# A change to a kernel

A Trainium2 kernel in raw Bass. Each change is traced through the code before it is run; then its result is given, and at the end why.

## The inputs

From the reference program:

~~~python
kernel_name = 'mk_decoder_postln_d1_seqx_r4_5ae26f'
~~~

The reference program's inputs, by name, type and shape:

~~~text
x: float32 [16, 112, 256]
ctx_768: float32 [16, 375, 192]
L0_attn_Wq: float32 [256, 256]
L0_attn_Wk: float32 [256, 64]
L0_attn_Wv: float32 [256, 64]
L0_attn_Wo: float32 [256, 256]
L0_xattn_Wq: float32 [256, 1024]
L0_xattn_Wk: float32 [192, 1024]
L0_xattn_Wv: float32 [192, 1024]
L0_xattn_Wout: float32 [1024, 256]
L0_xattn_bout: float32 [256]
L0_ffn_W1: float32 [1024, 256]
L0_ffn_b1: float32 [1024]
L0_ffn_W2: float32 [256, 1024]
L0_ffn_b2: float32 [256]
~~~

## The kernel

This version passes the check below. Parts that the changes do not touch are left out, as marked.

~~~python
from contextlib import ExitStack
import concourse.bass as bass
from concourse import mybir
F32 = mybir.dt.float32
F16 = mybir.dt.float16
ALU = mybir.AluOpType
ACT = mybir.ActivationFunctionType
AX = mybir.AxisListType
P = 128
NB, T, D = 16, 112, 256
NT = NB * T
NH_S, NG, DH_S = 16, 4, 16
# ... lines 13 to 15 left out
NKEY = NB * SC
NH, DH = 8, 128
INNER = NH * DH
# ... lines 19 to 21 left out
NKT = -(-NKEY // P)
LAST_KEYS = NKEY - (NKT - 1) * P
NKP = NKT * P
GT = 4
NGRP = -(-NKT // GT)
QB = 256
NQB = NT // QB
QT = QB // P
KC = GT * P
QC = 448
NQC = NT // QC
VW = 2 * DH + 1
OW = DH + 1
SIM_SCALE = 1.5 * DH ** -0.5
LIFT = 5.545177444479562 / SIM_SCALE
WA_Q, WA_K, WA_V = 0, NJ * P, NJ * P + P
WA_N = WA_V + NG * DH_S
CH = 1000
W12 = D * FF // P
WP = W12 // 4
# ... lines 42 to 50 stand in the diff
        SBUF = nc.sbuf_usable_end // 32 * 32 - base
        top.enter_context(nc.sbuf_tensor("slab", [P, SBUF // 4], F32))
        def at(off, name, shape, dt):
            return nc.alloc_sbuf_tensor_at(name, shape, dt, offset=base + off)
        def sem(name):
            return top.enter_context(nc.semaphore(name))
        def credit(eng, s, n):
# ... lines 58 to 73 stand in the diff
        ident = at(14336, "ident", [P, P], F32)
        ident16 = at(14848, "ident16", [P, P], F16)
        stats = at(15104, "stats", [T, NB, 6], F32)
        meanvar = at(15488, "meanvar", [T, NB, 2], F32)
        rstd = at(15616, "rstd", [T, NB], F32)
        b1s = at(15680, "b1s", [P, FF // P], F32)
        ctx_hi, ctx_lo, ctx_s = [at(CTX + i * NKP * 2, n, [P, NKP], F16)
                                 for i, n in enumerate(("ctx_hi", "ctx_lo", "ctx_s"))]
        w32 = at(CTX, "w32", [P, 2 * W12], F32)
# ... lines 83 to 95 stand in the diff
        res2 = at(KREG, "res2", [T, NB, D], F32)
        o_part = o_dram[:, 0:NH * OW]
# ... lines 98 to 103 stand in the diff
            n = [0]
            def run(ins):
                n[0] += 1
                ins.then_inc(s, 1)
                eng.wait_ge(s, n[0])
            return run
        class LayerNorm:
            def __init__(self, tag, first_bank, resid, norm_buf):
                self.bank, self.resid, self.norm_buf = first_bank, resid, norm_buf
                self.agg, self.sq, self.n, self.t, self.hi, self.lo, self.cp = [
                    sem(tag + n) for n in ("agg", "sqrt", "norm", "tr", "hi", "lo", "copy")]
# ... lines 115 to 125 left out
            def normalise(self, v, b, r):
                v.wait_ge(self.cp, b + 1)
                v.wait_ge(self.t, b + 1)
                v.tensor_scalar(self.norm_buf[r], self.resid[:, b, :], meanvar[:, b, 0:1],
                                rstd[:, bass.ds(b, 1)], ALU.subtract, ALU.mult).then_inc(self.n, 1)
# ... lines 131 to 133 left out
            def transpose(self, pe, b, r):
                pe.wait_ge(self.n, b + 1)
                pe.wait_ge(self.lo, b + 1)
# ... lines 137 to 140 left out
            def high(self, a, b, r):
                a.wait_ge(self.t, b + 3)
                a.activation(yT_hi[:, :, bass.ds(b * T, T)],
                             psum[:, self.bank + r, 0:2 * T].rearrange("p (k t) -> p k t", k=2),
                             ACT.Copy).then_inc(self.hi, 1)
            def low(self, v, b, r):
                v.wait_ge(self.hi, b + 1)
                v.tensor_tensor(yT_lo[:, :, bass.ds(b * T, T)],
                                psum[:, self.bank + r, 0:2 * T].rearrange("p (k t) -> p k t", k=2),
                                yT_hi[:, :, bass.ds(b * T, T)], ALU.subtract).then_inc(self.lo, 1)
# ... lines 151 to 171 left out
        s_x, s_wa, s_wo, s_res = sem("a_x"), sem("a_wa"), sem("a_wo"), sem("a_res")
        s_xh, s_xs = sem("a_xh"), sem("a_xs")
        s_stage = [sem(f"a_stage{r}") for r in range(2)]
        s_staged = sem("a_staged")
        s_const, s_g, s_prep, s_split = sem("a_const"), sem("a_g"), sem("a_prep"), sem("a_split")
        s_pj, s_ph, s_pl = sem("a_pj"), sem("a_ph"), sem("a_pl")
        (s_s, s_mx, s_sub, s_exp, s_T, s_ptc, s_av, s_rd, s_nrm, s_at, s_atc, s_wop, s_add, s_bn) = [
            sem("a_" + n) for n in ("s", "mx", "sub", "exp", "T", "ptc", "av", "rd", "nrm", "at",
                                    "atc", "wop", "add", "bn")]
        def halves(n, src):
            return [(lambda st: st[:, 0, 0:n], src[0:P]), (lambda st: st[0:64, 1, 0:n], src[P:CD]),
                    (lambda st: st[64:P, 1, 0:n], src[P:CD])]
        tasks = [[(lambda st: st[:, :, 0:INNER], Wq.rearrange("(k p) n -> p k n", p=P))],
                 halves(INNER, Wk), halves(INNER, Wv)]
        tasks += [halves(CH, ctxT[:, c * CH:(c + 1) * CH]) for c in range(NKEY // CH)]
        with nc.Block() as block:
            @block.sync
            def _(sp):
                sp.dma_start(x32[:, :, :], xT.rearrange("(k p) t -> p k t", p=P)).then_inc(s_x, 16)
                sp.dma_start(wa32[:, :, :], WA.rearrange("(k p) n -> p k n", p=P)).then_inc(s_wa, 16)
                sp.dma_start(wo32[:, :, :], Wo.rearrange("(k p) n -> p k n", p=P)).then_inc(s_wo, 16)
                sp.dma_start(res[:, :, :], x.rearrange("(b t) d -> t b d", t=T)).then_inc(s_res, 16)
                sp.dma_start(bout_b[:, :], bout.unsqueeze(0).broadcast_to([T, D])).then_inc(s_bias, 16)
                sp.dma_start(b1s[:, :], b1).then_inc(s_bias, 16)
                for i, task in enumerate(tasks):
                    if i >= 2:
# ... lines 198 to 203 stand in the diff
                run(g.memset(ident[:, :], 0.0))
                g.affine_select(out=ident[:, :], in_=ident[:, :], compare_op=ALU.not_equal, fill=1.0,
                                base=0, pattern=[[-1, P]], channel_multiplier=1).then_inc(s_const, 1)
                g.wait_ge(s_const, 1)
                run(g.tensor_copy(ident16[:, :], ident[:, :]))
# ... lines 209 to 216 stand in the diff
                    loaded[i % 2] += 16 * len(task)
                    g.wait_ge(s_stage[i % 2], loaded[i % 2])
# ... lines 219 to 233 stand in the diff
                        hi, lo, s = [t[:, c0:c0 + CH] for t in (ctx_hi, ctx_lo, ctx_s)]
                        run(g.tensor_copy(hi, st[:, 0, 0:CH]))
                        run(g.tensor_tensor(lo, st[:, 0, 0:CH], hi, ALU.subtract))
                        run(g.tensor_copy(s, st[:, 1, 0:CH]))
                        s_low = ctx_s[64:P, c0:c0 + CH]
                        run(g.tensor_tensor(s_low, st[64:P, 1, 0:CH], s_low, ALU.subtract))
                    if i == 3:
                        for t in (ctx_hi, ctx_lo, ctx_s):
                            run(g.tensor_copy(t[:, NKEY:NKP], t[:, 0:NKP - NKEY]))
                    g.sem_inc(s_staged, 1)
            @block.tensor
            def _(pe):
                pe.wait_ge(s_split, 2)
                with pe.Fori(0, NQC) as c:
                    cols = bass.ds(c * QC, QC)
# ... lines 249 to 268 left out
                def scores(b, r):
                    u = b * 2 + r
                    pe.wait_ge(s_sub, u + 1)
                    tok = bass.ds(b * T, T)
                    for jj in range(2):
                        j = 2 * r + jj
                        for n, (q, k) in enumerate(((q_hi, kb_hi), (q_hi, kb_lo), (q_lo, kb_hi))):
                            mm = pe.matmul(psum[0:T, j, 0:NG * T].rearrange("p (g t) -> p g t", g=NG),
                                           lhsT=q[:, j, tok], rhs=k[:, :, tok],
                                           start=(n == 0), stop=(n == 2))
                    mm.then_inc(s_s, 1)
# ... lines 280 to 335 left out
            def _(a):
                a.wait_ge(s_wa, 16)
                a.activation(wa_hi[:, :, :], wa32[:, :, :], ACT.Copy, scale=WSCALE).then_inc(s_split, 1)
                with a.Fori(0, NQC) as c:
                    cols = bass.ds(c * QC, QC)
# ... lines 341 to 383 left out
            def _(v):
                v.memset(kb_hi[:, :, :].bitcast(F32), 0.0).then_inc(s_prep, 1)
                def split_x(c):
                    cols = slice(c * QC, (c + 1) * QC)
                    v.tensor_copy(yT_hi[:, :, cols], x32[:, :, cols]).then_inc(s_xh, 1)
                    v.wait_ge(s_xh, c + 1)
                    v.tensor_tensor(yT_lo[:, :, cols], x32[:, :, cols], yT_hi[:, :, cols],
                                    ALU.subtract).then_inc(s_xs, 1)
# ... lines 392 to 394 left out
                v.scalar_tensor_tensor(wa_lo[:, :, :], wa32[:, :, :], WSCALE, wa_hi[:, :, :],
                                       ALU.mult, ALU.subtract).then_inc(s_split, 1)
# ... lines 397 to 400 left out
                with v.Fori(0, NQC) as c:
                    cols = bass.ds(c * QC, QC)
                    for j in range(NJ):
                        v.wait_ge(s_ph, c * 8 + j + 1)
                        v.scalar_tensor_tensor(q_lo[:, j, cols], psum[:, j, 0:QC], 1 / WSCALE,
                                               q_hi[:, j, cols], ALU.mult, ALU.subtract).then_inc(s_pl, 1)
                    for g in range(NG):
                        rows32 = slice(g * DPAD, (g + 1) * DPAD)
                        v.wait_ge(s_ph, c * 8 + NJ + g + 1)
                        v.scalar_tensor_tensor(kb_lo[rows32, g, cols], psum[rows32, NJ, 0:QC], 1 / WSCALE,
                                               kb_hi[rows32, g, cols], ALU.mult,
                                               ALU.subtract).then_inc(s_pl, 1)
# ... lines 413 to 416 left out
                def shift(b, r):
# ... lines 418 to 424 left out
                    for c in range(2):
                        ins = v.tensor_tensor(
# ... lines 427 to 429 left out
                    ins.then_inc(s_sub, 1)
                def normalise(b, r):
# ... lines 432 to 438 left out
                    for jj in range(2):
                        ins = v.tensor_tensor(
                            heads[:, 2 * r + jj, :, :], av[:, 4 * jj:4 * jj + 4, 0:DH_S],
                            rden[:, 4 * jj:4 * jj + 4].unsqueeze(2).broadcast_to([T, 4, DH_S]), ALU.mult)
                    ins.then_inc(s_nrm, 1)
# ... lines 444 to 465 left out
                batch(0, first=True)
                with v.Fori(1, NB - 1) as b:
                    batch(b)
                batch(NB - 1, last=True)
                normalise(NB - 1, 1)
# ... lines 471 to 477 stand in the diff
        e_hi = [at(EREG + i * 2048, f"e_hi{i}", [P, GT * QB], F16) for i in range(NEH)]
        e_lo = [at(EREG + (NEH + i) * 2048, f"e_lo{i}", [P, GT * QB], F16) for i in range(NEL)]
# ... lines 480 to 487 stand in the diff
                                     for i, n in enumerate(("scale", "above_of", "below_of"))]
        o_buf = at(SMALL + 160, "o_buf", [P, QT, OW], F32)
        (s_qk, s_kept, s_max, s_sub, s_hi, s_exp, s_cast, s_lo, s_av, s_fold2, s_fold, s_bc, s_ohi, s_oev, s_od,
         s_init) = [
            sem("b_" + n) for n in ("qk", "kept", "max", "sub", "hi", "exp", "cast", "lo", "av", "fold2", "fold",
                                    "bc", "ohi", "oev", "od", "init")]
        s_side, s_half, s_free = sem("b_side"), sem("b_half"), sem("b_free")
        s_w, s_abs, s_t, s_tern = sem("b_w"), sem("b_abs"), sem("b_t"), sem("b_ternary")
        s_wh, s_wl = sem("b_wout_hi"), sem("b_wout_lo")
        ln = LayerNorm("ln1_", 0, res, [t[0:T, :] for t in rows])
        st_full, st_hi, st_free = sem("st_full"), sem("st_hi"), sem("st_free")
        ST_BANKS = 6
        side16 = psum[:, 7, 0:QB // 2].bitcast(F16)
        def tiles_of(s):
            return NKT % GT if s == LAST_S else GT
        def cols_of(s):
# ... lines 504 to 509 stand in the diff
                return ("v", s - 8, 0) if s >= 8 else None
            if s == MAX_S + 1:
                return ("t", 0, h) if n + 1 < NBLK else None
            if s == 10:
# ... lines 514 to 532 stand in the diff
        def start(eng, task, norm_first, norm_second):
            for c in range(4):
                for half in range(2):
                    for r in range(2):
                        norm_first(c * 4 + 2 * half + r, r)
                    for x in range(2 - half):
                        task(c * 3 + 2 * half + x)
                    for r in range(2):
                        norm_second(c * 4 + 2 * half + r, r)
            for n in range(2):
                task(NGRP + n)
# ... lines 544 to 620 stand in the diff
                    pe.wait_ge(s_free, number)
                    for t in range(QT):
                        mm = pe.transpose(side16[:, t * P:(t + 1) * P], fold[:, t * P:(t + 1) * P], ident16[:, :])
                    mm.then_inc(s_side, 1)
                def spread(n, n_at, number):
                    pe.wait_ge(s_free, number + 1)
                    if n >= 0:
                        pe.wait_ge(s_sub, n_at * NGRP + NGRP)
# ... lines 629 to 631 left out
                                       start=True, stop=True)
                    mm.then_inc(s_bc, 1)
                def step(n, s, past=0):
                    n_at = n + past * NQB
                    number = side_number(n, s) + past * HEAD_SIDES
# ... lines 637 to 654 stand in the diff
                        transposes(n_at, number)
                def blocks(first, last, past=0):
                    for n in range(first, last):
                        for s in range(NGRP):
                            step(n, s, past)
# ... lines 660 to 666 stand in the diff
                with pe.Fori(0, NH // 2 - 2) as pairs:
                    blocks(2 * NQB, 4 * NQB, pairs * 2)
                blocks((NH - 2) * NQB, NBLK - 1)
                for s in range(NGRP):
                    step(NBLK - 1, s)
                    if s == 6:
                        pe.wait_ge(s_free, side_number(NBLK, 0))
# ... lines 674 to 677 left out
            def _(a):
                def keep_scores(f):
                    s = f % NGRP
                    a.wait_ge(s_qk, f + 1)
                    if f >= SLOTS:
                        a.wait_ge(s_lo, f - SLOTS + 1)
# ... lines 684 to 689 left out
                def exp_half(f):
                    n = cols_of(f % NGRP)
                    a.wait_ge(s_sub, f + 1)
                    if f >= NEH:
                        a.wait_ge(s_av, f - NEH + 1)
                    a.activation(e_hi[f % NEH][:, 0:n], ring[:, f % SLOTS, 0:n], ACT.Exp,
                                 scale=SIM_SCALE).then_inc(s_hi, 1)
                def exp_full(f):
                    slot = ring[:, f % SLOTS, 0:cols_of(f % NGRP)]
                    a.wait_ge(s_sub, f + 1)
                    if f % 2 == 0:
# ... lines 701 to 707 stand in the diff
                    elif what == "k":
                        cols = slice(index * KC, index * KC + tiles_of(index) * P)
# ... lines 710 to 716 stand in the diff
                    a.wait_ge(s_av, n * NGRP + NGRP)
                    if n > 0:
                        a.wait_ge(s_od, n * 16)
                    a.activation(o_buf[:, :, :], psum[:, 4:6, 0:OW], ACT.Copy).then_inc(s_ohi, 1)
                def start_task(number):
                    what, index = START[number]
                    a.wait_ge(st_full, number + 1)
                    bank = 2 + number % ST_BANKS
                    if what == "q":
                        dst, src = q_hi[:, index, :], psum[:, bank, 0:QB]
                    else:
                        n = tiles_of(index) * P
                        dst, src = k_hi[:, index * KC:index * KC + n], psum[:, bank, 0:n]
                    a.activation(dst, src, ACT.Copy, scale=1 / WSCALE).then_inc(st_hi, 1)
                ln.roots(a)
                start(a, start_task, lambda b, r: None, lambda b, r: ln.high(a, b, r))
                number = 0
                for f, n, s in steps():
# ... lines 735 to 743 left out
                    task = side_of(n, s)
# ... lines 745 to 750 left out
                    if n == NBLK - 1 and s < 4:
                        if s == 0:
                            a.wait_ge(s_wout, 16)
                        part = slice(2 * s, 2 * s + 2)
                        a.activation(wout_hi[:, part, :], wout32[:, part, :], ACT.Copy,
                                     scale=WSCALE).then_inc(s_wh, 1)
                store_output(NBLK - 1)
            @block.vector
            def _(v):
                def low_part(dst_hi, dst_lo, src):
                    return v.scalar_tensor_tensor(dst_lo, src, 1 / WSCALE, dst_hi, ALU.mult, ALU.subtract)
                def running_max(f):
                    s = f % NGRP
                    n = cols_of(s)
                    v.wait_ge(s_kept, f + 1)
                    if s == 0:
                        if f:
                            v.wait_ge(s_fold, f // NGRP)
                        ins = v.tensor_copy(run_max[:, :], pair(f))
                    else:
                        v.wait_ge(s_max, f)
                        ins = v.tensor_tensor(run_max[:, 0:n], pair(f)[:, 0:n], run_max[:, 0:n], ALU.max)
# ... lines 773 to 782 stand in the diff
                                    ALU.max).then_inc(s_free, 1)
                def subtract(f):
                    n, s = f // NGRP, f % NGRP
                    t = tiles_of(s)
                    slot = ring[:, f % SLOTS, 0:t * QB].rearrange("p (i q) -> p i q", i=t)
                    v.wait_ge(s_bc, n + 1)
                    v.scalar_tensor_tensor(slot, slot, LIFT, psum[:, 6, 0:QB].unsqueeze(1).broadcast_to([P, t, QB]),
                                           ALU.add, ALU.subtract).then_inc(s_sub, 1)
                def add_low(n):
                    v.wait_ge(s_ohi, n + 1)
# ... lines 793 to 799 stand in the diff
                    elif what == "k":
                        cols = slice(index * KC, index * KC + tiles_of(index) * P)
# ... lines 802 to 809 stand in the diff
                    what, index = START[number]
                    v.wait_ge(st_hi, number + 1)
                    bank = 2 + number % ST_BANKS
                    if what == "q":
                        ins = low_part(q_hi[:, index, :], q_lo[:, index, :], psum[:, bank, 0:QB])
                    else:
                        n = tiles_of(index) * P
                        cols = slice(index * KC, index * KC + n)
                        ins = low_part(k_hi[:, cols], k_lo[:, cols], psum[:, bank, 0:n])
                    ins.then_inc(st_free, 1)
# ... lines 820 to 832 left out
                def ternary(piece):
                    cols, of = slice(piece * WP, (piece + 1) * WP), slice(piece // 4, piece // 4 + 1)
                    if piece:
                        v.wait_ge(s_tern, 2 * piece)
                    v.tensor_scalar(below[:, :], w32[:, cols], below_of[:, of], None,
                                    ALU.is_lt).then_inc(s_tern, 1)
                    v.wait_ge(s_tern, 2 * piece + 1)
                    v.scalar_tensor_tensor(w12t[:, cols], w32[:, cols], above_of[:, of], below[:, :],
                                           ALU.is_gt, ALU.subtract).then_inc(s_tern, 1)
                def low_wout(part):
                    v.wait_ge(s_wh, part + 1)
                    of = slice(2 * part, 2 * part + 2)
                    v.scalar_tensor_tensor(wout_lo[:, of, :], wout32[:, of, :], WSCALE, wout_hi[:, of, :],
# ... lines 846 to 854 stand in the diff
                    if s != MAX_S + 2 and 0 <= ready < NF_ALL:
                        subtract(ready)
                    if s == 0 and n > 0:
                        add_low(n - 1)
                    if f + LEAD < NF_ALL:
                        running_max(f + LEAD)
                    if s == MAX_S + 2 and 0 <= ready < NF_ALL:
                        subtract(ready)
                    task = side_of(n, s)
                    if task is not None:
                        if task[0] == "t":
                            rows_max(number)
# ... lines 867 to 869 left out
                        number += 1
                    if s == MAX_S and n + 1 < NBLK:
# ... lines 872 to 874 left out
                    if n == NBLK - 2 and s >= 8:
                        weight_sum(s - 8)
                    if n == NBLK - 1:
# ... lines 878 to 880 left out
                        elif s == 6:
                            v.wait_ge(s_side, number + 1)
# ... lines 883 to 886 left out
                add_low(NBLK - 1)
            @block.gpsimd
            def _(g):
                credit(g, ln.cp, 2)
                g.wait_ge(s_bias, 32)
# ... lines 892 to 897 stand in the diff
                    slot = ring[:, f % SLOTS, 0:n]
                    g.wait_ge(s_exp, f + 1)
                    if f >= NEL:
                        g.wait_ge(s_av, f - NEL + 1)
                    if f % 2:
                        casts += 1
                        g.tensor_copy(e_hi[f % NEH][:, 0:n], slot).then_inc(s_cast, 1)
                        g.wait_ge(s_cast, casts)
                    g.tensor_tensor(e_lo[f % NEL][:, 0:n], slot, e_hi[f % NEH][:, 0:n],
                                    ALU.subtract).then_inc(s_lo, 1)
            @block.sync
            def _(sp):
                sp.wait_ge(ln.cp, NB + 2)
                sp.dma_start(res_dram.rearrange("(b t) d -> t b d", t=T), res[:, :, :]).then_inc(s_keep, 16)
                def store(h, qb):
                    sp.wait_ge(s_oev, h * NQB + qb + 1)
                    sp.dma_start(o_part[qb * QB:(qb + 1) * QB, h * OW:(h + 1) * OW].rearrange(
                        "(t p) w -> p t w", p=P), o_buf[:, :, :]).then_inc(s_od, 16)
# ... lines 916 to 921 stand in the diff
                                     W1T.rearrange("(k p) n -> p k n", p=P)).then_inc(s_w, 16)
                        sp.dma_start(w32[:, W12:2 * W12].rearrange("p (k n) -> p k n", k=FF // P),
                                     W2T.rearrange("(k p) n -> p k n", p=P)).then_inc(s_w, 16)
                        sp.dma_start(b2_b[:, :], b2.unsqueeze(0).broadcast_to([T, D])).then_inc(s_b2, 16)
                        sp.dma_start(wout32[:, :, :], Wout.rearrange("(h d) n -> d h n", d=DH)).then_inc(s_wout, 16)
                    if (h, qb) == (NH - 1, NQB - 3):
                        sp.wait_ge(s_free, side_number(NBLK - 2, 0))
                        for r in range(2):
                            sp.wait_ge(s_od, (NBLK - NQB + 1) * 16)
                            sp.dma_start(raw[r][:, :, :].rearrange("p h w -> p (h w)"),
                                         o_part[r * T:(r + 1) * T, :]).then_inc(s_raw[r], 16)
                        sp.wait_ge(s_qk, NF_ALL)
                        sp.dma_start(res2[:, :, :], res_dram.rearrange("(b t) d -> t b d", t=T)).then_inc(s_back, 16)
        w1t = w12t[:, 0:W12].rearrange("p (k n) -> p k n", k=2)
        w2t = w12t[:, W12:2 * W12].rearrange("p (k n) -> p k n", k=FF // P)
        o_sum = [at(RING + r * 4096, f"o_sum{r}", [T, NH, DH], F32) for r in range(2)]
# ... lines 938 to 940 left out
        (s_rd, s_on, s_tr, s_hi, s_lo, s_wp, s_add, s_bn) = [
            sem("c_" + n) for n in ("rd", "on", "tr", "hi", "lo", "wp", "add", "bn")]
        with nc.Block() as block:
            @block.sync
            def _(sp):
                sp.wait_ge(s_od, NBLK * 16)
                with counted(sp, 2, NB, 2) as b:
                    for r in range(2):
                        sp.wait_ge(s_on, b + r - 1)
                        sp.dma_start(raw[r][:, :, :].rearrange("p h w -> p (h w)"),
                                     o_part[bass.ds((b + r) * T, T), :]).then_inc(s_raw[r], 16)
            @block.vector
            def _(v):
                def normalise(b, r):
                    v.wait_ge(s_raw[r], b * 8 + 16)
                    v.reciprocal(rden[r][:, :], raw[r][:, :, DH]).then_inc(s_rd, 1)
# ... lines 957 to 961 left out
                def low(b, r):
                    v.wait_ge(s_hi, b + (r + 1))
                    v.tensor_tensor(oT_lo[r][:, :, :].rearrange("p (c h) t -> p c (h t)", c=2),
                                    psum[:, 2 * r:2 * r + 2, 0:4 * T],
                                    oT_hi[r][:, :, :].rearrange("p (c h) t -> p c (h t)", c=2),
                                    ALU.subtract).then_inc(s_lo, 1)
# ... lines 968 to 994 left out
            def _(a):
                with counted(a, 0, NB, 2) as b:
                    for r in range(2):
                        a.wait_ge(s_tr, b + (r + 3))
                        a.wait_ge(s_wp, b + (r + 1))
                        a.activation(oT_hi[r][:, :, :].rearrange("p (c h) t -> p c (h t)", c=2),
                                     psum[:, 2 * r:2 * r + 2, 0:4 * T], ACT.Copy).then_inc(s_hi, 1)
            @block.tensor
            def _(pe):
                def transposes(b, r):
                    pe.wait_ge(s_on, b + (r + 1))
                    pe.wait_ge(s_lo, b + (r + 1))
# ... lines 1007 to 1010 left out
                def project(b, r):
                    pe.wait_ge(s_lo, b + (r + 3))
# ... lines 1013 to 1028 left out
        NF, NI = FF // P, QC // T
# ... lines 1030 to 1036 left out
        (s_f1, s_ge, s_hh, s_hl, s_f2, s_add, s_bn, s_agg, s_sq, s_n3, s_out) = [
            sem("d_" + n) for n in ("f1", "ge", "hh", "hl", "f2", "add", "bn", "agg", "sq", "n3", "out")]
        ln2 = LayerNorm("ln2_", 6, res2, norm_buf2)
        with nc.Block() as block:
            @block.tensor
            def _(pe):
# ... lines 1043 to 1051 left out
                def chunk(c, last=False):
                    pe.wait_ge(ln2.lo, c * NI + NI + 2)
# ... lines 1054 to 1073 left out
            def _(a):
                def chunk(c, last=False):
                    for f in range(NF):
                        a.wait_ge(s_f1, c * NF + f + 1)
                        a.wait_ge(s_hl, c * NF + f + 1)
                        ins = a.activation(h32[f % 2][:, :], psum[:, f % 4, 0:QC], ACT.Gelu,
# ... lines 1080 to 1082 left out
                        if f % 2 == 0:
                            ins = a.activation(hT_hi[:, f, :], psum[:, f % 4, 0:QC], ACT.Gelu,
                                               bias=b1s[:, f:f + 1])
                        ins.then_inc(s_ge, 1)
# ... lines 1087 to 1100 left out
            def _(v):
# ... lines 1102 to 1110 left out
                def third_norm(c):
# ... lines 1112 to 1121 left out
                    for i in range(NI):
                        batch = res2[:, c * NI + i, :]
                        v.tensor_scalar(batch, batch, meanvar3[:, i, 0:1], rstd3[:, i:i + 1],
                                        ALU.subtract, ALU.mult).then_inc(s_n3, 1)
# ... lines 1126 to 1128 left out
                def chunk(c, last=False):
                    ahead = c * NI + NI
# ... lines 1131 to 1133 left out
                    for f in range(NF):
# ... lines 1135 to 1138 left out
                        v.tensor_tensor(hT_lo[:, f, :], h32[f % 2][:, :], hT_hi[:, f, :],
                                        ALU.subtract).then_inc(s_hl, 1)
# ... lines 1141 to 1161 left out
            def _(g):
# ... lines 1163 to 1168 left out
            def _(sp):
                with counted(sp, 0, NB, 2) as b:
                    sp.wait_ge(s_n3, b + 2)
                    sp.dma_start(out[bass.ds(b * T, 2 * T), :].rearrange("(i t) d -> t i d", t=T),
                                 res2[:, bass.ds(b, 2), :]).then_inc(s_out, 16)
                sp.wait_ge(s_out, NB * 8)
# ... lines 1175 to 1202 left out
~~~

## The check

Each version is built for the chip and then run in the instruction-level simulator with its race detector on. The run must end, and the outputs must be finite and agree with the reference within bounds. A version can fail by a data race, a semaphore race, a deadlock, NaN or inf, wrong values, a read of memory that it has not written, or a refusal by the build. The simulator fills memory that was never written with NaN and refuses most reads of bytes that still belong to an earlier tile.

## Change 1, to the kernel above

~~~diff
--- before.py
+++ after.py
@@ -42,9 +42,12 @@
 NBLK = NH * NQB
 NF_ALL = NBLK * NGRP
 LEAD, SLOTS = 17, 16
-SUB_AHEAD, EXP_AHEAD, NEH, NEL = 4, 3, 4, 3
+SUB_AHEAD, EXP_AHEAD, NEH, NEL = 4, 3, 4, 4
 LAST_S = NGRP - 1
 MAX_S = (NGRP - 1) - (LEAD - NGRP)
+MAIN_G = 9
+MAIN_T = MAIN_G * GT
+NW = 12
 def build(nc, xT, x, WA, Wo, ctxT, Wq, Wk, Wv, Wout, bout, W1T, b1, W2T, b2, o_dram, out):
     with ExitStack() as top:
         base = -(-nc.sbuf_base // 32) * 32
@@ -58,16 +61,17 @@
             eng.sem_inc(s, n)
         psum = top.enter_context(nc.psum_tensor("psum", [P, 8, 512], F32))
         CTX = 15712
-        WQ = CTX + 3 * NKP * 2
-        WKV = WQ + 8192
-        KREG = WKV + 16384
+        WREG = CTX + 3 * NKP * 2
+        VREG2 = WREG + 2 * NW * 256
+        KREG = VREG2 + 18528
         VREG = KREG + 2 * NKP * 2
-        QREG = VREG + 24160
+        VTAIL = VREG + 18528
+        QREG = VTAIL + 5664
         RING = QREG + 2048
         EREG = RING + SLOTS * 4096
         RUN = EREG + (NEH + NEL) * 2048
         FOLD = RUN + 2048
-        SMALL = FOLD + 1536
+        SMALL = FOLD + 512
         assert SMALL + 1216 <= SBUF
         yT_hi = at(0, "yT_hi", [P, 2, NT], F16)
         yT_lo = at(7168, "yT_lo", [P, 2, NT], F16)
@@ -83,13 +87,12 @@
         w12t = at(CTX + 16384, "w12t", [P, 2 * W12], F16)
         b2_b = at(CTX + 24576, "b2_b", [T, D], F32)
         wout32 = at(CTX + 25600, "wout32", [P, NH, D], F32)
-        wq_hi = at(WQ, "wq_hi", [P, 2, INNER], F16)
-        wq_lo = at(WQ + 4096, "wq_lo", [P, 2, INNER], F16)
-        wkv = {n: [at(WKV + (4 * i + j) * 2048, f"w{n}_{part}", [P, INNER], F16)
-                   for j, part in enumerate(("hi", "lo", "s_hi", "s_lo"))] for i, n in enumerate("kv")}
-        raw = [at(WQ, "raw0", [T, NH, OW], F32), at(WKV + 8192, "raw1", [T, NH, OW], F32)]
-        wout_hi = at(WKV, "wout_hi", [P, NH, D], F16)
-        wout_lo = at(WKV + 4096, "wout_lo", [P, NH, D], F16)
+        wall = at(WREG, "wall", [P, NH, NW, DH], F16)
+        wpack = [at(WREG + i * NW * 256, f"wpack{i}", [P, NW, DH], F16) for i in range(2)]
+        raw = [at(VREG + r * 4128, f"raw{r}", [T, NH, OW], F32) for r in range(2)]
+        wout_hi = at(VREG + 8256, "wout_hi", [P, NH, D], F16)
+        wout_lo = at(VREG + 12352, "wout_lo", [P, NH, D], F16)
+        w_dram = nc.dram_tensor("w_scratch", (NH, P, NW * DH), F16, kind="Internal").ap()
         res = at(RING + 12 * 4096, "res", [T, NB, D], F32)
         rows = [at(RING + 11 * 4096 + r * 1024, f"rows{r}", [P, D], F32) for r in range(2)]
         bout_b = at(RING + 11 * 4096 + 2048, "bout_b", [T, D], F32)
@@ -98,6 +101,7 @@
         res_dram = o_dram[:, NH * OW:NH * OW + D]
         s_raw, s_b2, s_bias = [sem(f"raw{r}") for r in range(2)], sem("b2"), sem("bias")
         s_keep, s_back, s_wout = sem("res_out"), sem("res_back"), sem("wout")
+        s_wsave, s_pack = sem("w_saved"), sem("w_pack")
         def counted(eng, start, end, step):
             return eng.Fori(start, end - step + 1, step)
         def chain(eng, s):
@@ -198,6 +202,8 @@
                         sp.wait_ge(s_staged, i - 1)
                     for dst, src in task:
                         sp.dma_start(dst(stage[i % 2]), src).then_inc(s_stage[i % 2], 16)
+                sp.dma_start(w_dram[2:NH].rearrange("h p n -> p h n"),
+                             wall[:, 2:NH, :, :].rearrange("p h c d -> p h (c d)")).then_inc(s_wsave, 16)
             @block.gpsimd
             def _(g):
                 run = chain(g, s_g)
@@ -209,8 +215,8 @@
                 g.memset(kb_lo[:, :, :].bitcast(F32), 0.0).then_inc(s_prep, 1)
                 g.memset(vs[:, :, :, :], 1.0).then_inc(s_prep, 1)
                 g.wait_ge(s_prep, 3)
-                for n in "kv":
-                    run(g.memset(wkv[n][3][64:P, :], 0.0))
+                for c in (7, 11):
+                    run(g.memset(wall[64:P, :, c, :], 0.0))
                 loaded = [0, 0]
                 for i, task in enumerate(tasks):
                     st = stage[i % 2]
@@ -219,15 +225,17 @@
                     if i < 3:
                         flat = st[:, :, 0:INNER]
                         run(g.tensor_scalar(flat, flat, WSCALE, 1.0, ALU.mult, ALU.mult))
+                        top_rows, rest = [st[:, k, 0:INNER].rearrange("p (h d) -> p h d", h=NH) for k in range(2)]
                     if i == 0:
-                        run(g.tensor_copy(wq_hi[:, :, :], flat))
-                        run(g.tensor_tensor(wq_lo[:, :, :], flat, wq_hi[:, :, :], ALU.subtract))
+                        for k, src in enumerate((top_rows, rest)):
+                            run(g.tensor_copy(wall[:, :, k, :], src))
+                            run(g.tensor_tensor(wall[:, :, 2 + k, :], src, wall[:, :, k, :], ALU.subtract))
                     elif i in (1, 2):
-                        hi, lo, s_hi, s_lo = wkv["kv"[i - 1]]
-                        run(g.tensor_copy(hi[:, :], st[:, 0, 0:INNER]))
-                        run(g.tensor_tensor(lo[:, :], st[:, 0, 0:INNER], hi[:, :], ALU.subtract))
-                        run(g.tensor_copy(s_hi[:, :], st[:, 1, 0:INNER]))
-                        run(g.tensor_tensor(s_lo[0:64, :], st[0:64, 1, 0:INNER], s_hi[0:64, :],
+                        c = 4 * i
+                        run(g.tensor_copy(wall[:, :, c, :], top_rows))
+                        run(g.tensor_tensor(wall[:, :, c + 1, :], top_rows, wall[:, :, c, :], ALU.subtract))
+                        run(g.tensor_copy(wall[:, :, c + 2, :], rest))
+                        run(g.tensor_tensor(wall[0:64, :, c + 3, :], rest[0:64], wall[0:64, :, c + 2, :],
                                             ALU.subtract))
                     else:
                         c0 = (i - 3) * CH
@@ -471,7 +479,8 @@
                 residual(NB - 1)
         k_hi = at(KREG, "k_hi", [P, NKP], F16)
         k_lo = at(KREG + NKP * 2, "k_lo", [P, NKP], F16)
-        v_all = at(VREG, "v_all", [P, NKT, VW], F16)
+        v_main = [at(o, f"v_main{i}", [P, MAIN_T, VW], F16) for i, o in enumerate((VREG, VREG2))]
+        v_tail = at(VTAIL, "v_tail", [P, NKT - MAIN_T, VW], F16)
         q_hi = at(QREG, "qx_hi", [P, 2, QB], F16)
         q_lo = at(QREG + 1024, "qx_lo", [P, 2, QB], F16)
         ring = at(RING, "ring", [P, SLOTS, GT * QB], F32)
@@ -480,8 +489,7 @@
         ones = at(CTX + 33792, "ones", [P, P], F32)
         run_max = at(RUN, "run_max", [P, GT * QB], F16)
         below = at(RUN, "below", [P, WP], F32)
-        fold2 = at(FOLD, "fold2", [P, 2 * QB], F16)
-        fold = at(FOLD + 1024, "fold", [P, QB], F16)
+        fold = at(FOLD, "fold", [P, QB], F16)
         row_max = at(SMALL, "row_max", [P, QT], F16)
         sum_p = at(SMALL + 32, "sum_p", [P, 8], F32)
         scale, above_of, below_of = [at(SMALL + 64 + 32 * i, n, [P, 2], F32)
@@ -504,6 +512,9 @@
             return tiles_of(s) * QB
         def pair(f):
             return psum[:, 2 * (f % 2):2 * (f % 2) + 2, :].rearrange("p c x -> p (c x)")
+        V_TAIL = {2: 9, 4: 10, 6: 11}
+        V_NEXT = {2: 0, 4: 1, 6: 2}
+        K_NEXT = [{8: 0, 9: 1, 11: 2}, {0: 3, 2: 4, 4: 5, 6: 6, 8: 7, 9: 8}, {0: 9, 2: 10, 4: 11}]
         def side_of(n, s):
             h, qb = n // NQB, n % NQB
             if n == -2:
@@ -514,19 +525,23 @@
                 return ("q", n + 3, (n + 3) // NQB) if n + 3 < NBLK else None
             if n == -1:
                 return ("v", s + 4, 0) if s < 5 else None
-            if qb == 0 and s < 3:
-                return "v", s + 9, h
-            if h < NH - 1 and qb == NQB - 3 and s >= 8:
-                return "k", {8: 0, 9: 1, 11: 2}[s], h + 1
-            if h < NH - 1 and qb == NQB - 2 and s < 10:
-                return "k", s + 3 if s < 7 else s + 2, h + 1
-            if h < NH - 1 and qb == NQB - 1 and s > 0:
-                return "v", {8: 6, 9: 7, 11: 8}[s] if s > 7 else s - 1, h + 1
-            return None
+            if qb == 0:
+                return ("v", V_TAIL[s], h) if s in V_TAIL else None
+            if h == NH - 1:
+                return None
+            if qb < 4:
+                return ("v", V_NEXT[s] + 3 * (qb - 1), h + 1) if s in V_NEXT else None
+            return ("k", K_NEXT[qb - 4][s], h + 1) if s in K_NEXT[qb - 4] else None
+        ORDER = [(n, s) for n in range(-2, NBLK) for s in range(NGRP) if (n, s) >= (-2, NGRP - LEAD % NGRP)]
+        SIDES = [(n, s, side_of(n, s)) for n, s in ORDER if side_of(n, s) is not None]
+        DONE = {task: i + 1 for i, (n, s, task) in enumerate(SIDES)}
         def side_number(n, s):
-            before = [(m, t) for m in range(-2, n + 1) for t in range(NGRP) if (m, t) < (n, s)]
-            return sum(side_of(m, t) is not None for m, t in before if (m, t) >= (-2, NGRP - LEAD % NGRP))
+            return sum((m, t) < (n, s) for m, t, task in SIDES)
         HEAD_SIDES = side_number(NQB, 0) - side_number(0, 0)
+        def v_of(h, g):
+            if g < MAIN_G:
+                return v_main[h % 2][:, g * GT:(g + 1) * GT, :]
+            return v_tail[:, (g - MAIN_G) * GT:(g - MAIN_G) * GT + tiles_of(g), :]
         def steps():
             return [(f, f // NGRP, f % NGRP) for f in range(-LEAD, NF_ALL)]
         START = [("k", c) for c in range(NGRP)] + [("q", 0), ("q", 1)]
@@ -544,77 +559,86 @@
         with nc.Block() as block:
             @block.tensor
             def _(pe):
-                def scores(f, more, s, qpar):
+                def scores(f, more, more_sides, s, qpar):
                     if f >= 2:
                         pe.wait_ge(s_max, more + (f - 1))
+                    n, head = f // NGRP, f // NGRP // NQB
+                    if s == 0 and n >= 2:
+                        pe.wait_ge(s_free, more_sides + DONE["q", n, head])
+                    if n % NQB == 0 and n > 0:
+                        pe.wait_ge(s_free, more_sides + DONE["k", s, head])
                     for i in range(tiles_of(s)):
                         keys = slice((s * GT + i) * P, (s * GT + i + 1) * P)
                         for n, (k, q) in enumerate(((k_hi, q_hi), (k_hi, q_lo), (k_lo, q_hi))):
                             mm = pe.matmul(psum[:, 2 * (f % 2) + i // 2, (i % 2) * QB:(i % 2 + 1) * QB],
                                            lhsT=k[:, keys], rhs=q[:, qpar, :], start=(n == 0), stop=(n == 2))
                     mm.then_inc(s_qk, 1)
-                def attend(f, more):
+                def attend(f, more, more_sides):
                     s = f % NGRP
                     pe.wait_ge(s_lo, more + (f + 1))
                     e_hi_f, e_lo_f = e_hi[s % NEH], e_lo[s % NEL]
+                    n, h = f // NGRP, f // NGRP // NQB
+                    if n % NQB == 0:
+                        pe.wait_ge(s_free, more_sides + DONE["v", s, h])
+                    v_f = v_of(h, s)
                     for i in range(tiles_of(s)):
                         tile = s * GT + i
                         last_tile = tile == NKT - 1
                         keys = slice(0, LAST_KEYS if last_tile else P)
                         for t in range(QT):
                             cols = slice(i * QB + t * P, i * QB + (t + 1) * P)
-                            pe.matmul(psum[:, 4 + t, 0:VW], lhsT=e_hi_f[keys, cols], rhs=v_all[keys, tile, :],
+                            pe.matmul(psum[:, 4 + t, 0:VW], lhsT=e_hi_f[keys, cols], rhs=v_f[keys, i, :],
                                       start=(s == 0 and i == 0), stop=False)
                             mm = pe.matmul(psum[:, 4 + t, 0:OW], lhsT=e_lo_f[keys, cols],
-                                           rhs=v_all[keys, tile, 0:OW], start=False, stop=last_tile)
+                                           rhs=v_f[keys, i, 0:OW], start=False, stop=last_tile)
                     mm.then_inc(s_av, 1)
-                def key_product(bank, hd, c):
-                    whi, wlo, wshi, wslo = wkv["k"]
+                def key_product(bank, h, c):
+                    whi, wlo, wshi, wslo = [wpack[h % 2][:, 4 + j, :] for j in range(4)]
                     n = cols_of_keys(c)
                     for x, (w, y) in enumerate(((whi, ctx_hi), (whi, ctx_lo), (wlo, ctx_hi),
                                                 (wshi, ctx_s), (wslo, ctx_s))):
-                        mm = pe.matmul(psum[:, bank, 0:n], lhsT=w[:, hd], rhs=y[:, c * KC:c * KC + n],
+                        mm = pe.matmul(psum[:, bank, 0:n], lhsT=w, rhs=y[:, c * KC:c * KC + n],
                                        start=(x == 0), stop=(x == 4))
                     return mm
-                def value_product(bank, hd, g):
-                    whi, wlo, wshi, wslo = wkv["v"]
+                def value_product(bank, h, g):
+                    whi, wlo, wshi, wslo = [wpack[h % 2][:, 8 + j, :] for j in range(4)]
                     for i in range(tiles_of(g)):
                         keys = slice((g * GT + i) * P, (g * GT + i + 1) * P)
                         for x, (y, w) in enumerate(((ctx_hi, whi), (ctx_hi, wlo), (ctx_lo, whi),
                                                     (ctx_s, wshi), (ctx_s, wslo))):
-                            mm = pe.matmul(psum[:, bank, i * DH:(i + 1) * DH], lhsT=y[:, keys], rhs=w[:, hd],
+                            mm = pe.matmul(psum[:, bank, i * DH:(i + 1) * DH], lhsT=y[:, keys], rhs=w,
                                            start=(x == 0), stop=(x == 4))
                     return mm
-                def query_product(bank, hd, q0):
+                def query_product(bank, h, q0):
                     for x, (k, w, y) in enumerate([(k, w, y) for k in range(2) for w, y in (
-                            (wq_hi, yT_hi), (wq_hi, yT_lo), (wq_lo, yT_hi))]):
-                        mm = pe.matmul(psum[:, bank, 0:QB], lhsT=w[:, k, hd], rhs=y[:, k, q0:q0 + QB],
-                                       start=(x == 0), stop=(x == 5))
+                            (0, yT_hi), (0, yT_lo), (2, yT_hi))]):
+                        mm = pe.matmul(psum[:, bank, 0:QB], lhsT=wpack[h % 2][:, w + k, :],
+                                       rhs=y[:, k, q0:q0 + QB], start=(x == 0), stop=(x == 5))
                     return mm
                 def cols_of_keys(c):
                     return tiles_of(c) * P
-                def columns(h):
-                    return bass.ds(h * DH, DH)
                 def start_task(number):
                     what, index = START[number]
                     if number >= ST_BANKS:
                         pe.wait_ge(st_free, number - ST_BANKS + 1)
                     bank = 2 + number % ST_BANKS
                     if what == "k":
-                        key_product(bank, columns(0), index).then_inc(st_full, 1)
+                        key_product(bank, 0, index).then_inc(st_full, 1)
                     else:
                         if index == 0:
                             pe.wait_ge(ln.lo, NB + 2)
-                        query_product(bank, columns(0), index * QB).then_inc(st_full, 1)
+                        query_product(bank, 0, index * QB).then_inc(st_full, 1)
                 def side(n, s, past, number):
                     what, index, h = side_of(n, s)
                     pe.wait_ge(s_free, number)
                     if what == "k":
-                        mm = key_product(7, columns(h + past), index)
+                        mm = key_product(7, h, index)
                     elif what == "v":
-                        mm = value_product(7, columns(h + past), index)
+                        if index == 0 and h >= 2:
+                            pe.wait_ge(s_pack, past * 16 + (h - 1) * 16)
+                        mm = value_product(7, h, index)
                     else:
-                        mm = query_product(7, columns(h + past), index % NQB * QB)
+                        mm = query_product(7, h, index % NQB * QB)
                     mm.then_inc(s_side, 1)
                 def transposes(n_at, number):
                     pe.wait_ge(s_fold, n_at + 2)
@@ -637,18 +661,16 @@
                     ahead = s + LEAD
                     target, ts = n + ahead // NGRP, ahead % NGRP
                     if target < NBLK:
-                        if s == MAX_S + 1 and n >= 0:
-                            pe.wait_ge(s_free, number)
-                        scores(n * NGRP + ahead, past * NQB * NGRP, ts, target % 2)
+                        scores(n * NGRP + ahead, past * NQB * NGRP, past * HEAD_SIDES, ts, target % 2)
                     task = side_of(n, s)
                     if task is not None and task[0] != "t":
                         side(n, s, past, number)
                     if n >= 0 and s == 1:
                         if n >= 1:
                             pe.wait_ge(s_oev, n_at)
-                        attend(n * NGRP, past * NQB * NGRP)
+                        attend(n * NGRP, past * NQB * NGRP, past * HEAD_SIDES)
                     if n >= 0 and s > 0:
-                        attend(n * NGRP + s, past * NQB * NGRP)
+                        attend(n * NGRP + s, past * NQB * NGRP, past * HEAD_SIDES)
                     if s == MAX_S + 2 and -1 <= n < NBLK - 1:
                         spread(n, n_at, number - 1)
                     if task is not None and task[0] == "t":
@@ -660,7 +682,7 @@
                 credit(pe, ln.t, 2)
                 start(pe, start_task, lambda b, r: None, lambda b, r: ln.transpose(pe, b, r))
                 pe.wait_ge(st_free, len(START))
-                pe.wait_ge(s_init, 1)
+                pe.wait_ge(s_init, 3)
                 for f, n, s in steps()[0:LEAD]:
                     step(n, s)
                 blocks(0, 2 * NQB)
@@ -701,7 +723,7 @@
                         a.wait_ge(s_hi, f // 2 + 1)
                     a.activation(slot, slot, ACT.Exp, scale=SIM_SCALE).then_inc(s_exp, 1)
                 def high_half(n, s, number):
-                    what, index, _ = side_of(n, s)
+                    what, index, h = side_of(n, s)
                     a.wait_ge(s_side, number + 1)
                     if what == "q":
                         dst, src = q_hi[:, index % 2, :], psum[:, 7, 0:QB]
@@ -710,7 +732,9 @@
                         dst, src = k_hi[:, cols], psum[:, 7, 0:tiles_of(index) * P]
                     else:
                         t = tiles_of(index)
-                        dst = v_all[:, index * GT:index * GT + t, 0:DH]
+                        if index == 0 and h == 1:
+                            a.wait_ge(s_init, 3)
+                        dst = v_of(h, index)[:, :, 0:DH]
                         src = psum[:, 7, 0:t * DH].rearrange("p (g d) -> p g d", g=t)
                     a.activation(dst, src, ACT.Copy, scale=1 / WSCALE).then_inc(s_half, 1)
                 def store_output(n):
@@ -773,10 +797,11 @@
                     ins.then_inc(s_max, 1)
                 def fold_max(n):
                     v.wait_ge(s_max, n * NGRP + NGRP)
-                    v.tensor_tensor(fold2[:, :], run_max[:, 0:2 * QB], run_max[:, 2 * QB:4 * QB],
+                    v.tensor_tensor(run_max[:, 0:2 * QB], run_max[:, 0:2 * QB], run_max[:, 2 * QB:4 * QB],
                                     ALU.max).then_inc(s_fold2, 1)
                     v.wait_ge(s_fold2, n + 1)
-                    v.tensor_tensor(fold[:, :], fold2[:, 0:QB], fold2[:, QB:2 * QB], ALU.max).then_inc(s_fold, 1)
+                    v.tensor_tensor(fold[:, :], run_max[:, 0:QB], run_max[:, QB:2 * QB],
+                                    ALU.max).then_inc(s_fold, 1)
                 def rows_max(number):
                     v.wait_ge(s_side, number + 1)
                     v.tensor_reduce(row_max[:, :], side16.rearrange("p (t k) -> p t k", t=QT), AX.X,
@@ -793,7 +818,7 @@
                     v.tensor_tensor(o_buf[:, :, 0:DH], psum[:, 4:6, OW:VW], o_buf[:, :, 0:DH],
                                     ALU.add).then_inc(s_oev, 1)
                 def low_half(n, s, halves):
-                    what, index, _ = side_of(n, s)
+                    what, index, h = side_of(n, s)
                     v.wait_ge(s_half, halves)
                     if what == "q":
                         ins = low_part(q_hi[:, index % 2, :], q_lo[:, index % 2, :], psum[:, 7, 0:QB])
@@ -802,8 +827,8 @@
                         ins = low_part(k_hi[:, cols], k_lo[:, cols], psum[:, 7, 0:tiles_of(index) * P])
                     else:
                         t = tiles_of(index)
-                        group = slice(index * GT, index * GT + t)
-                        ins = low_part(v_all[:, group, 0:DH], v_all[:, group, OW:VW],
+                        group = v_of(h, index)
+                        ins = low_part(group[:, :, 0:DH], group[:, :, OW:VW],
                                        psum[:, 7, 0:t * DH].rearrange("p (g d) -> p g d", g=t))
                     ins.then_inc(s_free, 1)
                 def start_task(number):
@@ -846,9 +871,10 @@
                                            ALU.mult, ALU.subtract).then_inc(s_wl, 1)
                 credit(v, ln.lo, 2)
                 ln.statistics(v)
-                v.memset(v_all[:, :, DH:OW], 1.0).then_inc(s_init, 1)
+                v.memset(v_main[0][:, :, DH:OW], 1.0).then_inc(s_init, 1)
+                v.memset(v_tail[:, :, DH:OW], 1.0).then_inc(s_init, 1)
                 start(v, start_task, lambda b, r: ln.normalise(v, b, r), lambda b, r: ln.low(v, b, r))
-                v.wait_ge(s_init, 1)
+                v.wait_ge(s_init, 2)
                 number, halves = 0, 0
                 for f, n, s in steps():
                     ready = f + SUB_AHEAD
@@ -892,6 +918,8 @@
                 with counted(g, 0, NB, 2) as b:
                     for r in range(2):
                         ln.keep(g, b + r, r, bout_b[:, :])
+                g.wait_ge(s_wsave, 16)
+                g.memset(v_main[1][:, :, DH:OW], 1.0).then_inc(s_init, 1)
                 casts = 0
                 for f in range(NF_ALL):
                     n = cols_of(f % NGRP)
@@ -916,6 +944,11 @@
                 for n in range(NBLK):
                     h, qb = n // NQB, n % NQB
                     store(h, qb)
+                    if qb == 3 and h + 2 < NH:
+                        sp.wait_ge(s_free, DONE["q", (h + 1) * NQB - 1, h])
+                        sp.wait_ge(s_wsave, 16)
+                        sp.dma_start(wpack[h % 2][:, :, :].rearrange("p c d -> p (c d)"),
+                                     w_dram[h + 2]).then_inc(s_pack, 16)
                     if (h, qb) == (NH - 1, 1):
                         sp.wait_ge(s_free, side_number(n, 0))
                         sp.dma_start(w32[:, 0:W12].rearrange("p (k n) -> p k n", k=2),
~~~

### Trace

1. The diff, hunk by hunk.
   - Constants: NEL goes 3→4; MAIN_G=9, MAIN_T=36 and NW=12 are new.
   - Layout: WREG, VREG2 and VTAIL replace WQ and WKV; FOLD shrinks to 512 bytes.
   - Buffers: `wall` and `wpack` replace the weight tiles, `raw`/`wout_*` move to VREG, and `w_dram` is new. New semaphores are s_wsave and s_pack.
   - First block: sync saves heads 2..7 of `wall`; gpsimd writes the weights into `wall`.
   - `v_all` splits into two `v_main` and one `v_tail`; `fold2` goes.
   - The `side_of` schedule changes, with DONE and `v_of` added.
   - PE: `scores` and `attend` gain s_free waits, one wait in `step` goes, products read `wpack`, and s_init is awaited at 3.
   - ScalarE and VectorE address values through `v_of`; folding is in place; s_init gets three increments.
   - Sync reloads `wpack`.

2. Sizes. The old `v_all` took 24160 bytes at 514 a tile, so NKT=47, NKP=6016, NGRP=12, MAX_S=6, NQB=7, NBLK=56. `v_main` needs 36·514=18504 (18528 given); `v_tail` needs 11·514=5654 (5664 given).
   Addresses: WREG=51808, VREG2=57952, KREG=76480, VREG=100544, VTAIL=119072, QREG=124736, RING=126784, EREG=192320, RUN=208704, FOLD=210752, SMALL=211264. The end is 212480 against 211328 before. The Trainium skill's SBUF page puts usable space near 208 KiB, which is 212992, less the unprinted base. That leaves at most 512 bytes; the assert decides, and its exact limit is not printed. `o_buf` ends at SMALL+1192, inside.

3. Does `wall` overlay anything new in the first block? It holds 8·12·256=24576 bytes, 51808..76384, exactly the old weight range. `wpack[0]` and `wpack[1]` are heads 0 and 1 (3072 bytes each). `v_main[1]` begins at 57952, precisely head 2.

4. Are the contents right? Query puts hi in slots 0,1 and lo in 2,3, and the product uses `w + k` with w in (0,0,2). Keys use c=4, values c=8, with slots c+3 = 7 and 11 zeroed on rows 64:P and written on 0:64. Every byte of `wall` is written, so the save reads no NaN.

5. Is the save issued too early? There are 3+6=9 tasks. At i=8 sync waits `s_staged` ≥ 7, so tasks 0..6 are over, weights included. Each gpsimd write goes through `run`, which waits for completion before `g.sem_inc(s_staged, 1)`.

6. Can `v_main[1]` be overwritten before the save ends? gpsimd does `g.wait_ge(s_wsave, 16)` before its memset; ScalarE waits `s_init` ≥ 3 for group 0 of head 1, and VectorE's low write follows s_half. The ones column, the hi part and the lo part are all behind the save.

7. s_init has two sources: can `v.wait_ge(s_init, 2)` be met by one VectorE memset plus gpsimd's? gpsimd's memset follows all 16 `ln.keep` calls. Their body is left out, but `normalise` both waits on `cp` and increments `n`, so keep evidently follows the normalised rows. Those normalisations sit behind both memsets on VectorE, a strict FIFO engine by the skill's TensorE page. Hence the third increment comes after the first two, and value 2 is VectorE's own. PE and ScalarE wait for all three. PE's wait at 3 needs only the layer norm and the save, neither of which waits for anything PE issues later, so no cycle.

8. Do counts agree? Per head: 7 t, 7 q, 3 tail, 9 next values, 12 keys = 38. Heads 0..6 are identical, so `past * HEAD_SIDES` is linear. Fori covers heads 2..5 with pairs 0 and 1; past is even, so `h % 2` holds. DONE has q from index 2 (step −1, s=10), values 0..3 at −2, 4..8 at −1, tails at 0, and keys for heads 1..7. No key is missing.

9. The removed wait `if s == MAX_S + 1 and n >= 0` protected q at the start of a block. Target n starts at step n−2, s=7, and now waits DONE["q", n, head], produced at step n−3, s=10. The old slot's last scores are at (n−3, s=6), before the new product, so both directions hold.

10. Keys have one buffer. At qb 4, s=8 scores already read group 1 of qb 6, so group 0 is free; s=9 and s=11 free 1 and 2. At qb 5, s=0 scores read group 5, and group 3 is rewritten. The new head's scores start at qb 5, s=7 with group 0; group 9 is scored at qb 6, s=4 and produced at s=0; 11 is scored at s=6, produced at s=4. Each wait names an earlier side, so PE does not wait on something it has yet to issue.

11. Values. Groups 0..8 of head h+1 go to the other `v_main` in qb 1..3, last read by head h−1. Tail 9 is rewritten at qb 0, s=2, after the previous head's attend at s=9 of its last block; PE matmuls complete in program order and the writer waits s_side. Group 9 is read at s=9 behind DONE.

12. Weight reload. Head h's last use of `wpack[h % 2]` is q 7h+6, at n=7h+3, s=10; sync waits exactly that DONE, which follows PE, ScalarE and VectorE. The next use is value group 0 of head h+2, with `s_pack` ≥ (h+1)·16: head 2 needs 16, head 7 needs 96, and six reloads occur (h=0..5). A second reload waits for a later head's q, after the first was awaited, so increments do not mix. The source waits s_wsave.

13. In-place folding: the first op writes exactly the addresses of its first input. The second waits `s_fold2`. The next `run_max` rewrite at s=0 waits s_fold for the earlier block. `below` shares RUN as it did; its use in the last block comes after the last fold.

14. `raw` and `wout_*` now lie in `v_main[0]`, up to VREG+16448. Head 7 uses `v_main[1]`. `raw` is loaded after s_od reaches 50·16, so block 49 is evicted and head 6's attends are over; wout writes occur in block 55. Later-phase buffers in lines 938 to 940 and 1030 to 1036 are left out, so overlap there cannot be checked.

15. NEL=4 divides 12, so `e_lo[s % NEL]` equals gpsimd's `f % NEL`; reuse waits s_av at f−3, and EREG has eight slots.

16. Weighing: no fault follows from the printed lines. The riskiest new access is the memset and value writes of `v_main[1]` over unsaved weights, closed by `g.wait_ge(s_wsave, 16)` and `a.wait_ge(s_init, 3)`. The remaining doubts are the tight slab and hidden overlays. The forecast is a pass.

Verdict before the run: it passes the check (chance of passing: 81 in 100).

### Result

The version read memory that it had not written, or went out of bounds.

~~~text
RuntimeError: Attempt to read data for sbuf tensor wpack0_65 (id: 23) accessed memory that's potentially conflicting with
  - wall_64 (line 57, 
~~~

## Trying a fix

The message refuses a read through `wpack0_65` (id 23) because its bytes potentially conflict with `wall_64`; "line 57" belongs to `wall_64`, and the text is cut there. Change 1 allocates `wall` at WREG and separate `wpack{i}` tensors over its heads 0 and 1. In the first block gpsimd writes only `wall`. The first `key_product(bank, 0, index)` then reads `wpack[0]`, whose first DMA comes only after head 0's last query. Equal addresses do not make bytes written through `wall` count as written through `wpack[0]`, so the line creating `wpack` sets the fault off; head 1 has it too. A repair has to make writer and reader use one tensor. Views of `wall` cover all products and reloads at once, without copies. The other printed overlays are written under their own names before being read.

~~~diff
--- before.py
+++ after.py
@@ -89,5 +89,5 @@
         wout32 = at(CTX + 25600, "wout32", [P, NH, D], F32)
         wall = at(WREG, "wall", [P, NH, NW, DH], F16)
-        wpack = [at(WREG + i * NW * 256, f"wpack{i}", [P, NW, DH], F16) for i in range(2)]
+        wpack = [wall[:, i, :, :] for i in range(2)]
         raw = [at(VREG + r * 4128, f"raw{r}", [T, NH, OW], F32) for r in range(2)]
         wout_hi = at(VREG + 8256, "wout_hi", [P, NH, D], F16)
~~~

Heads 0 and 1 are now written, read and reloaded as parts of `wall`, at the same addresses, shapes and counts, so the refused read is gone. `v_main[1]` still overlays heads 2 to 7 only, starting exactly where head 2 starts, which matters if ownership is tracked by bytes. The remaining risks are that overlay, indexing a view again, and faults hidden until now, such as the ordering of the three `s_init` increments. A pass is more likely than not. Chance of passing: 76 in 100.

The patched version passed the check.

The run confirms the cause: with `wpack` as views of `wall` the refusal is gone, and the view indexing, the `v_main[1]` overlay and the three `s_init` increments that the forecast doubted raised no complaint. The patch only quiets the check: addresses, data and waits stay as they were, so the program does the same work, and no part of the change is given up. The try's sentence on the other printed overlays rests partly on left-out lines, since writes such as those to `ones` and `o_sum` are not printed. The patched version was not run on a chip.

## Why change 1 failed

The deciding rule comes from the stated check, which refuses most reads of bytes that still belong to an earlier tile. Before the change, the key, value and query weights were written and read through the same `wkv`, `wq_hi` and `wq_lo` tensors, which protected these reads. By the code the bytes held the right weights, since gpsimd's `run` waits on each write. The fault shown is the checker's refusal; no chip run is shown.

On a chip. Only the checker objects to this; by the code and the pages no harm to the result on a chip follows (not run).

The trace in hindsight. Step 3 stopped short at "`wpack[0]` and `wpack[1]` are heads 0 and 1 (3072 bytes each)". The arithmetic is right, but the step went no further than equal addresses and did not ask whether a read through the second name is legal. Step 4 then closed with "Every byte of `wall` is written, so the save reads no NaN", which covers the save's read through `wall` and not PE's through `wpack`. No step asked who writes under the name `wpack` before `key_product`.

Step 16 was false in "no fault follows from the printed lines"; it put "hidden overlays" among the doubts, yet this overlay was printed. The side counts of step 8 and the reload values of step 12 hold.

To carry over. When a change places two named allocations on the same bytes, check that each read through a name finds its bytes last written through that same name; matching offsets and contents do not satisfy this checker, while a slice of the one tensor does.
